# First hand-synchronised version of a whole gated block: layernorm, column-softmax causal cross attention, second layernorm and fake-quantised gated FFN over five engines

A Trainium2 kernel in raw Bass, reviewed for correctness before it was run.

## The reference

~~~python
import numpy as np
import jax
import jax.numpy as jnp
def _softmax(x, axis=-1):
    return jax.nn.softmax(x, axis=axis)
def _gelu(x):
    return jax.nn.gelu(x, approximate=True)
def _silu(x):
    return jax.nn.silu(x)
def _sigmoid(x):
    return jax.nn.sigmoid(x)
def _layernorm(x, axis=-1, eps=1e-05):
    m = jnp.mean(x, axis=axis, keepdims=True)
    v = jnp.var(x, axis=axis, keepdims=True)
    return (x - m) / jnp.sqrt(v + eps)
def _scatter_add(tgt, idx, src, axis=0):
    return tgt.at[idx].add(src)
def _segment_sum(src, seg, n):
    return jax.ops.segment_sum(src, seg, n)
kernel_name = 'mk_flamingo_gated_d1_seqx_r4_978543'
def setup_inputs(seed: int=0):
    np.random.seed(seed)
    _w = jnp.asarray
    def _rec_inputs():
        import jax
        import jax.numpy as jnp
        _rk = jax.random.key(seed)
        x = 7.22e-05 + 1 * jax.random.normal(jax.random.fold_in(_rk, 1), (8, 256, 256), jnp.float32)
        _lenS = 256 - jax.random.randint(jax.random.fold_in(_rk, 7), (8,), 0, max(1, 256 // 4) + 1, jnp.int32)
        _lenS2 = 256 - jax.random.randint(jax.random.fold_in(_rk, 8), (8,), 0, max(1, 256 // 4) + 1, jnp.int32)
        _ctx_1024P = jax.random.normal(jax.random.fold_in(_rk, 11), (8, 16, 256), jnp.float32)
        _ctx_1024c = jax.random.dirichlet(jax.random.fold_in(_rk, 511), 0.3 * jnp.ones((16,), jnp.float32), (8, 256))
        _ctx_1024t = jnp.einsum('bsk,bkd->bsd', _ctx_1024c, _ctx_1024P)
        _ctx_1024t = _ctx_1024t * jax.lax.rsqrt(jnp.mean(jnp.square(_ctx_1024t)) + 1e-12) * 0.953939
        ctx_1024 = 4.13588e-05 + 0.999923 * (_ctx_1024t + 0.3 * jax.random.normal(jax.random.fold_in(_rk, 611), (8, 256, 256), jnp.float32))
        _g = jax.random.normal(jax.random.fold_in(_rk, 9001), (2, 1), jnp.float32)
        _g = jnp.sign(_g) * jnp.maximum(jnp.abs(_g), 1.0) + (_g == 0) * 1.0
        g_xattn = _g[0]
        g_ffn = _g[1]
        return (x, ctx_1024, g_xattn, g_ffn)
    x, ctx_1024, g_xattn, g_ffn = _rec_inputs()
    def _L0_xattn_setup():
        import jax, jax.numpy as jnp
        import numpy as np
        SEQD, EMBD, HEAD = (512, 256, 256)
        BATCH = 4
        key = jax.random.key(seed)
        ks = jax.random.split(key, 6)
        q = jax.random.normal(ks[0], (BATCH, SEQD, EMBD), dtype=jnp.float32)
        k = jax.random.normal(ks[1], (BATCH, SEQD, EMBD), dtype=jnp.float32)
        v = jax.random.normal(ks[2], (BATCH, SEQD, EMBD), dtype=jnp.float32)
        s = 1.0 / np.sqrt(EMBD)
        Wq = jax.random.uniform(ks[3], (HEAD, EMBD), jnp.float32, -s, s)
        Wk = jax.random.uniform(ks[4], (HEAD, EMBD), jnp.float32, -s, s)
        Wv = jax.random.uniform(ks[5], (HEAD, EMBD), jnp.float32, -s, s)
        return {'q': q, 'k': k, 'v': v, 'Wq': Wq, 'Wk': Wk, 'Wv': Wv}
    _L0_xattn_all = _L0_xattn_setup()
    _L0_xattn_in = {k: v for k, v in _L0_xattn_all.items() if k in ('Wq', 'Wk', 'Wv')}
    del _L0_xattn_all
    def _L0_ffn_setup():
        import jax, jax.numpy as jnp
        import numpy as np
        QMAX = 127.0
        def _ste_round(v):
            return v + jax.lax.stop_gradient(jnp.round(v) - v)
        def _act_fake_quant(x, clip_factor):
            scale = jax.nn.sigmoid(clip_factor) * jnp.max(jnp.abs(x)) / QMAX
            return jnp.clip(_ste_round(x / scale), -QMAX - 1.0, QMAX) * scale
        def _weight_fake_quant(w):
            scale = jnp.max(jnp.abs(w), axis=1, keepdims=True) / QMAX
            return jnp.clip(_ste_round(w / scale), -QMAX - 1.0, QMAX) * scale
        key = jax.random.key(seed)
        k1, k2, k3, k4 = jax.random.split(key, 4)
        B, S, H, I = (8, 2048, 256, 704)
        return {'x': jax.random.normal(k1, (B, S, H), dtype=jnp.float32), 'clip_x': jnp.full((1,), 4.0, dtype=jnp.float32), 'clip_down': jnp.full((1,), 4.0, dtype=jnp.float32), 'w_gate': jax.random.normal(k2, (I, H), dtype=jnp.float32) * 0.02, 'w_up': jax.random.normal(k3, (I, H), dtype=jnp.float32) * 0.02, 'w_down': jax.random.normal(k4, (H, I), dtype=jnp.float32) * 0.02}
    _L0_ffn_all = _L0_ffn_setup()
    _L0_ffn_in = {k: v for k, v in _L0_ffn_all.items() if k in ('clip_x', 'clip_down', 'w_gate', 'w_up', 'w_down')}
    del _L0_ffn_all
    return {'x': x, 'ctx_1024': ctx_1024, 'g_xattn': g_xattn, 'g_ffn': g_ffn, 'L0_xattn_Wq': _L0_xattn_in['Wq'], 'L0_xattn_Wk': _L0_xattn_in['Wk'], 'L0_xattn_Wv': _L0_xattn_in['Wv'], 'L0_ffn_clip_x': _L0_ffn_in['clip_x'], 'L0_ffn_clip_down': _L0_ffn_in['clip_down'], 'L0_ffn_w_gate': _L0_ffn_in['w_gate'], 'L0_ffn_w_up': _L0_ffn_in['w_up'], 'L0_ffn_w_down': _L0_ffn_in['w_down']}
def reference(x, ctx_1024, g_xattn, g_ffn, L0_xattn_Wq, L0_xattn_Wk, L0_xattn_Wv, L0_ffn_clip_x, L0_ffn_clip_down, L0_ffn_w_gate, L0_ffn_w_up, L0_ffn_w_down):
    import jax
    import jax.numpy as jnp
    def _L0_xattn_ref(q, k, v, Wq, Wk, Wv):
        import jax, jax.numpy as jnp
        import numpy as np
        SEQD, EMBD, HEAD = (512, 256, 256)
        BATCH = 4
        seqd = q.shape[1]
        qh = jnp.einsum('bse,he->bsh', q, Wq)
        kh = jnp.einsum('bse,he->bsh', k, Wk)
        vh = jnp.einsum('bse,he->bsh', v, Wv)
        scores = jnp.einsum('bqh,bkh->bqk', qh, kh) / jnp.sqrt(jnp.float32(HEAD))
        causal = jnp.tril(jnp.ones((seqd, seqd), dtype=bool))
        scores = jnp.where(causal, scores, -jnp.inf)
        probs = jax.nn.softmax(scores, axis=1)
        return jnp.einsum('bqk,bkh->bqh', probs, vh)
    def _L0_ffn_ref(x, clip_x, clip_down, w_gate, w_up, w_down):
        import jax, jax.numpy as jnp
        import numpy as np
        QMAX = 127.0
        def _ste_round(v):
            return v + jax.lax.stop_gradient(jnp.round(v) - v)
        def _act_fake_quant(x, clip_factor):
            scale = jax.nn.sigmoid(clip_factor) * jnp.max(jnp.abs(x)) / QMAX
            return jnp.clip(_ste_round(x / scale), -QMAX - 1.0, QMAX) * scale
        def _weight_fake_quant(w):
            scale = jnp.max(jnp.abs(w), axis=1, keepdims=True) / QMAX
            return jnp.clip(_ste_round(w / scale), -QMAX - 1.0, QMAX) * scale
        xq = _act_fake_quant(x, clip_x[0])
        gate = jnp.einsum('bsh,ih->bsi', xq, _weight_fake_quant(w_gate))
        up = jnp.einsum('bsh,ih->bsi', xq, _weight_fake_quant(w_up))
        h = _act_fake_quant(jax.nn.silu(gate) * up, clip_down[0])
        return jnp.einsum('bsi,hi->bsh', h, _weight_fake_quant(w_down))
    x = x + jnp.tanh(g_xattn[0]) * _L0_xattn_ref(_layernorm(x, axis=-1), ctx_1024, ctx_1024, L0_xattn_Wq, L0_xattn_Wk, L0_xattn_Wv)
    x = x + jnp.tanh(g_ffn[0]) * _L0_ffn_ref(_layernorm(x, axis=-1), L0_ffn_clip_x, L0_ffn_clip_down, L0_ffn_w_gate, L0_ffn_w_up, L0_ffn_w_down)
    return x
_drawn_inputs = setup_inputs
def setup_inputs(seed=0):
    import zlib
    import numpy as np
    out = dict(_drawn_inputs(seed))
    spreads = {}
    factors = {}
    for name, (base, spread) in spreads.items():
        noise = np.random.default_rng([zlib.crc32(name.encode()), seed]).standard_normal(out[name].shape)
        drawn = base * np.exp(spread * noise) if base else spread * noise
        out[name] = jnp.asarray(drawn.astype(out[name].dtype))
    for name, factor in factors.items():
        out[name] = (out[name] * factor).astype(out[name].dtype)
    return out
~~~

## The kernel

A first version; none has passed the check yet.

The kernel computes the whole block on one core in raw Bass, with one semaphore per producer step and ping-pong buffers by batch parity. `Wq` and `Wk` are folded into one matrix. Scores are built transposed, so the softmax over queries runs along the free axis, and its normaliser is folded into the value rows. Quantisation of the gate and up weights is hidden inside the attention loop. The FFN runs on integer-valued bf16 operands, rounded through int16, with all scales applied afterwards. The 64-row remainder of the hidden dimension is packed so that both token halves share one 128-partition slot.

~~~python
from contextlib import ExitStack
import concourse.bass as bass
from concourse import mybir
P = 128
F32 = mybir.dt.float32
BF16 = mybir.dt.bfloat16
I16 = mybir.dt.int16
ALU = mybir.AluOpType
ACT = mybir.ActivationFunctionType
AX = mybir.AxisListType
QMAX = 127.0
LN_EPS = 1e-5
MASKED = -1e30
def at_least(engine, sem, value):
    if not isinstance(value, int) or value > 0:
        engine.wait_ge(sem, value)
def wait_alone(engine, sem, value, met):
    if not isinstance(value, int):
        engine.wait_ge(*met)
    engine.wait_ge(sem, value)
def gated_block(nc, x, ctx_in, g_xattn, g_ffn, Wq, Wk, Wv, clip_x, clip_down, w_gate, w_up, w_down, out):
    B, S, D = x.shape
    I = w_gate.shape[0]
    KT = D // P
    QT = S // P
    NT = B * QT
    HALF = B * S // 2
    CH = 512
    FULL = I // P
    REST = I - FULL * P
    SLOTS = FULL + 1
    assert S == 256 and D == 256 and REST == P // 2 and B % 2 == 0 and HALF == 2 * CH
    SCORE_SCALE = float(D) ** -0.5
    x_tiles = x.rearrange("b (t p) d -> p (b t) d", p=P)
    ctx_tiles = ctx_in.rearrange("b (t p) d -> p (b t) d", p=P)
    out_tiles = out.rearrange("b (t p) d -> p (b t) d", p=P).rearrange("p (s c) d -> p s c d", s=2)
    with ExitStack() as stack:
        def sb(name, shape, dt=F32):
            return stack.enter_context(nc.sbuf_tensor(name, shape, dt))
        def sem(name):
            return stack.enter_context(nc.semaphore(name))
        xs = sb("xs", [P, NT, D])
        ctx_nat = [sb(f"ctx_nat{p}", [P, QT, D]) for p in range(2)]
        wq_sb = sb("wq_sb", [P, KT, D])
        wk_sb = sb("wk_sb", [P, KT, D])
        wv_sb = sb("wv_sb", [P, KT, D])
        wgu = sb("wgu", [P, SLOTS, 2, D])
        wd = sb("wd", [P, KT, SLOTS * P])
        scalars = sb("scalars", [P, 4])
        tanh_g = sb("tanh_g", [P, 2])
        exp_clip = sb("exp_clip", [P, 2])
        one_exp = sb("one_exp", [P, 2])
        sig_clip = sb("sig_clip", [P, 2])
        clip_scale = sb("clip_scale", [P, 2])
        ident = sb("ident", [P, P])
        ident_bf = sb("ident_bf", [P, P], BF16)
        causal = sb("causal", [P, P], BF16)
        ones = sb("ones", [P, P])
        minus_half = sb("minus_half", [P, QT])
        a_sb = sb("a_sb", [P, KT, D])
        wvT = sb("wvT", [P, KT, D])
        bn1 = sb("bn1", [P, QT, 6])
        bn2 = sb("bn2", [P, QT, 6])
        mv1 = [sb(f"mv1_{p}", [P, QT, 2]) for p in range(2)]
        mv2 = [sb(f"mv2_{p}", [P, QT, 2]) for p in range(2)]
        var1 = [sb(f"var1_{p}", [P, QT]) for p in range(2)]
        var2 = [sb(f"var2_{p}", [P, QT]) for p in range(2)]
        rstd1 = [sb(f"rstd1_{p}", [P, QT]) for p in range(2)]
        rstd2 = [sb(f"rstd2_{p}", [P, QT]) for p in range(2)]
        xn = [sb(f"xn{p}", [P, QT, D]) for p in range(2)]
        xnT = [sb(f"xnT{p}", [P, KT, S]) for p in range(2)]
        ctxT = [sb(f"ctxT{p}", [P, KT, S]) for p in range(2)]
        uT = [sb(f"uT{p}", [P, KT, S]) for p in range(2)]
        neg_max = [sb(f"neg_max{p}", [P, QT]) for p in range(2)]
        row_sum = [sb(f"row_sum{p}", [P, QT]) for p in range(2)]
        inv_sum = [sb(f"inv_sum{p}", [P, QT]) for p in range(2)]
        probs0 = [sb(f"probs0_{p}", [P, S]) for p in range(2)]
        probs1 = [sb(f"probs1_{p}", [P, P]) for p in range(2)]
        vh = [sb(f"vh{p}", [P, QT, D]) for p in range(2)]
        xn2 = [sb(f"xn2_{p}", [P, QT, D]) for p in range(2)]
        xn2T = sb("xn2T", [P, KT, B * S])
        xmax = sb("xmax", [P, B])
        wmax = sb("wmax", [P, SLOTS, 2])
        wscale = sb("wscale", [P, SLOTS, 2])
        winv = sb("winv", [P, SLOTS, 2])
        wgu_i16 = sb("wgu_i16", [P, 2, 2, D], I16)
        wgu_q = sb("wgu_q", [P, SLOTS, 2, D], BF16)
        wdmax = sb("wdmax", [P, KT])
        wdscale = sb("wdscale", [P, KT])
        wdinv = sb("wdinv", [P, KT])
        wd_i16 = sb("wd_i16", [P, KT, SLOTS * P], I16)
        wd_q = sb("wd_q", [P, KT, SLOTS * P], BF16)
        wguT = sb("wguT", [P, SLOTS, 2, KT, P], BF16)
        wdT = sb("wdT", [P, SLOTS, D], BF16)
        wd_diag = sb("wd_diag", [P, KT, P])
        wd_row = sb("wd_row", [P, D])
        col_max = sb("col_max", [P, 2])
        one_max = sb("one_max", [1, 2])
        act_scale = sb("act_scale", [P, 2])
        act_inv = sb("act_inv", [P, 2])
        gu_scale = sb("gu_scale", [P, SLOTS, 2])
        xq_i16 = sb("xq_i16", [P, KT, B * S], I16)
        xq = sb("xq", [P, KT, B * S], BF16)
        silu = [sb(f"silu{p}", [P, HALF]) for p in range(2)]
        unit_scale = [sb(f"unit_scale{p}", [P, 1]) for p in range(2)]
        hid = sb("hid", [P, 2 * FULL + 1, HALF])
        hmax = sb("hmax", [P, 2 * FULL + 1])
        out_scale = sb("out_scale", [P, D])
        hq_i16 = [sb(f"hq_i16_{p}", [P, 2 * FULL + 1, P], I16) for p in range(2)]
        hq = [sb(f"hq{p}", [P, 2 * FULL + 1, P], BF16) for p in range(2)]
        ffn = [sb(f"ffn{p}", [P, 2, D]) for p in range(2)]
        res = [sb(f"res{p}", [P, 2, D]) for p in range(2)]
        ps = stack.enter_context(nc.psum_tensor("ps", [P, 8, CH], F32))
        XT, CT, U, SC, VH, OUT, X2T, MISC = range(8)
        def bank(n):
            return ps[:, n, :]
        def bank2(n):
            return ps[:, n, :].rearrange("p (t d) -> p t d", t=2)
        qkv_in = sem("qkv_in")
        scalars_in = sem("scalars_in")
        x_in = [sem(f"x_in{p}") for p in range(2)]
        c_in = [sem(f"c_in{p}") for p in range(2)]
        wgu_in = sem("wgu_in")
        wd_in = sem("wd_in")
        zeroed = sem("zeroed")
        consts = sem("consts")
        tanh_done = sem("tanh_done")
        exp_clip_done = sem("exp_clip_done")
        clip_step = sem("clip_step")
        wv_tr = sem("wv_tr")
        a_mm = sem("a_mm")
        wvT_ready = sem("wvT_ready")
        a_ready = sem("a_ready")
        bn1_done = sem("bn1_done")
        mv1_done = sem("mv1_done")
        var1_done = sem("var1_done")
        rstd1_done = sem("rstd1_done")
        xn_ready = sem("xn_ready")
        tr_done = sem("tr_done")
        xnT_ready = sem("xnT_ready")
        ctxT_ready = sem("ctxT_ready")
        u_done = sem("u_done")
        uT_ready = sem("uT_ready")
        scores_done = sem("scores_done")
        max_done = sem("max_done")
        exp_done = sem("exp_done")
        inv_sum_done = sem("inv_sum_done")
        vh_done = sem("vh_done")
        vh_ready = sem("vh_ready")
        attn_done = sem("attn_done")
        x1_done = sem("x1_done")
        bn2_done = sem("bn2_done")
        mv2_done = sem("mv2_done")
        var2_done = sem("var2_done")
        rstd2_done = sem("rstd2_done")
        xn2_ready = sem("xn2_ready")
        tr2_done = sem("tr2_done")
        xn2T_ready = sem("xn2T_ready")
        xmax_done = sem("xmax_done")
        wmax_done = sem("wmax_done")
        wscale_done = sem("wscale_done")
        winv_done = sem("winv_done")
        wint_done = sem("wint_done")
        wgu_q_done = [sem(f"wgu_q_done{p}") for p in range(2)]
        wdmax_done = sem("wdmax_done")
        wdscale_done = sem("wdscale_done")
        wdinv_done = sem("wdinv_done")
        wdint_done = sem("wdint_done")
        wd_q_done = sem("wd_q_done")
        wgu_tr = sem("wgu_tr")
        wguT_ready = sem("wguT_ready")
        wd_tr = sem("wd_tr")
        wdT_ready = sem("wdT_ready")
        wd_diag_done = sem("wd_diag_done")
        wd_row_mm = sem("wd_row_mm")
        wd_row_ready = sem("wd_row_ready")
        col_max_done = sem("col_max_done")
        max_turned = sem("max_turned")
        one_max_done = sem("one_max_done")
        max_spread = sem("max_spread")
        act_scale_done = sem("act_scale_done")
        act_inv_done = sem("act_inv_done")
        gu_scale_done = sem("gu_scale_done")
        xq_int_done = [sem(f"xq_int_done{p}") for p in range(2)]
        xq_ready = sem("xq_ready")
        gate_done = sem("gate_done")
        up_done = sem("up_done")
        silu_done = sem("silu_done")
        unit_scale_done = sem("unit_scale_done")
        hid_done = sem("hid_done")
        hmax_done = sem("hmax_done")
        out_scale_done = sem("out_scale_done")
        hq_int_act = sem("hq_int_act")
        hq_int_dve = sem("hq_int_dve")
        hq_ready = sem("hq_ready")
        down_done = sem("down_done")
        ffn_done = sem("ffn_done")
        res_done = sem("res_done")
        stored = [sem(f"stored{p}") for p in range(2)]
        block = stack.enter_context(nc.Block())
        @block.sync
        def _(sp):
            def load_x(b, j, p):
                at_least(sp, x_in[p], 16 * j)
                sp.dma_start(xs[:, bass.ds(QT * b, QT), :], x_tiles[:, bass.ds(QT * b, QT), :]).then_inc(x_in[p], 16)
            def load_ctx(b, j, p):
                at_least(sp, tr_done, b - 1)
                sp.dma_start(ctx_nat[p][:], ctx_tiles[:, bass.ds(QT * b, QT), :]).then_inc(c_in[p], 16)
            load_x(0, 0, 0)
            sp.dma_start(wk_sb[:], Wk.rearrange("(t p) d -> p t d", p=P)).then_inc(qkv_in, 16)
            load_ctx(0, 0, 0)
            load_x(1, 0, 1)
            load_ctx(1, 0, 1)
            for n, w in enumerate((w_gate, w_up)):
                sp.dma_start(wgu[:, 0:FULL, n, :],
                             w[0:FULL * P, :].rearrange("(t p) d -> p t d", p=P)).then_inc(wgu_in, 16)
                for q in range(2):
                    sp.dma_start(wgu[q * REST:(q + 1) * REST, FULL, n, :], w[FULL * P:I, :]).then_inc(wgu_in, 16)
            with sp.Fori(1, B // 2) as j:
                for p in range(2):
                    load_x(2 * j + p, j, p)
                    load_ctx(2 * j + p, j, p)
            wd_rows = w_down.rearrange("(t p) i -> p t i", p=P)
            sp.dma_start(wd[:, :, 0:I], wd_rows).then_inc(wd_in, 16)
            sp.dma_start(wd[:, :, I:SLOTS * P], wd_rows[:, :, FULL * P:I]).then_inc(wd_in, 16)
            def store(c, k, p):
                sp.wait_ge(res_done, c + 1)
                sp.dma_start(out_tiles[:, :, bass.ds(c, 1), :].rearrange("p s c d -> p s (c d)"),
                             res[p][:]).then_inc(stored[p], 16)
            with sp.Fori(0, 4) as k:
                for p in range(2):
                    store(2 * k + p, k, p)
            for p in range(2):
                sp.wait_ge(stored[p], 16 * 4)
        @block.gpsimd
        def _(pool):
            nc.gpsimd.memset(ident[:], 0.0).then_inc(zeroed, 1)
            nc.gpsimd.memset(causal[:], 0.0).then_inc(zeroed, 1)
            nc.gpsimd.memset(minus_half[:], -0.5).then_inc(consts, 1)
            nc.gpsimd.memset(ones[:], 1.0).then_inc(consts, 1)
            pool.wait_ge(zeroed, 2)
            nc.gpsimd.affine_select(out=ident[:], in_=ident[:], compare_op=ALU.not_equal, fill=1.0, base=0,
                                    pattern=[[-1, P]], channel_multiplier=1).then_inc(consts, 1)
            nc.gpsimd.affine_select(out=causal[:], in_=causal[:], compare_op=ALU.is_ge, fill=MASKED, base=0,
                                    pattern=[[1, P]], channel_multiplier=-1).then_inc(consts, 1)
            pool.wait_ge(consts, 4)
            nc.gpsimd.tensor_copy(ident_bf[:], ident[:]).then_inc(consts, 1)
            def rstd(b, p, var_done, var, dst, done):
                pool.wait_ge(var_done, b + 1)
                nc.gpsimd.tensor_tensor(dst[p][:], var[p][:], minus_half[:], ALU.pow).then_inc(done, 1)
            def weight_ints(s, p):
                pool.wait_ge(wint_done, s + 1)
                nc.gpsimd.tensor_copy(wgu_q[:, bass.ds(s, 1), :, :].rearrange("p s n d -> p (s n d)"),
                                      wgu_i16[:, p, :, :].rearrange("p n d -> p (n d)")).then_inc(wgu_q_done[p], 1)
            rstd(0, 0, var1_done, var1, rstd1, rstd1_done)
            rstd(1, 1, var1_done, var1, rstd1, rstd1_done)
            with pool.Fori(0, B // 2 - 1) as j:
                for p in range(2):
                    b = 2 * j + p
                    rstd(b + 2, p, var1_done, var1, rstd1, rstd1_done)
                    rstd(b, p, var2_done, var2, rstd2, rstd2_done)
                    weight_ints(b, p)
            rstd(B - 2, 0, var2_done, var2, rstd2, rstd2_done)
            pool.wait_ge(wdint_done, KT)
            nc.gpsimd.tensor_copy(wd_q[:], wd_i16[:]).then_inc(wd_q_done, 1)
            rstd(B - 1, 1, var2_done, var2, rstd2, rstd2_done)
            def add_residual(c, k, p):
                pool.wait_ge(ffn_done, c + 1)
                at_least(pool, stored[p], 16 * k)
                x1 = xs[:].rearrange("p (s c) d -> p s c d", s=2)[:, :, bass.ds(c, 1), :]
                nc.gpsimd.tensor_tensor(res[p][:], ffn[p][:], x1.rearrange("p s c d -> p s (c d)"),
                                        ALU.add).then_inc(res_done, 1)
            for p in range(2):
                add_residual(p, 0, p)
            with pool.Fori(1, 4) as k:
                for p in range(2):
                    add_residual(2 * k + p, k, p)
        @block.tensor
        def _(pe):
            def transposes(b, j, p):
                pe.wait_ge(xn_ready, b + 1)
                at_least(pe, xnT_ready, b)
                for e in range(KT):
                    for t in range(QT):
                        nc.tensor.transpose(bank2(XT)[:, e, t * P:(t + 1) * P], xn[p][:, t, e * P:(e + 1) * P],
                                            ident[:])
                pe.wait_ge(c_in[p], 16 * (j + 1))
                at_least(pe, ctxT_ready, b)
                for e in range(KT):
                    for t in range(QT):
                        last = nc.tensor.transpose(bank2(CT)[:, e, t * P:(t + 1) * P],
                                                   ctx_nat[p][:, t, e * P:(e + 1) * P], ident[:])
                last.then_inc(tr_done, 1)
            def project_queries(b, p):
                pe.wait_ge(xnT_ready, b + 1)
                at_least(pe, uT_ready, b)
                for f in range(KT):
                    for e in range(KT):
                        last = nc.tensor.matmul(bank2(U)[:, f, :], a_sb[:, e, f * P:(f + 1) * P], xnT[p][:, e, :],
                                                start=(e == 0), stop=(e == KT - 1))
                last.then_inc(u_done, 1)
            def scores(b, p):
                pe.wait_ge(uT_ready, b + 1)
                pe.wait_ge(ctxT_ready, b + 1)
                at_least(pe, exp_done, b)
                for k, (c0, n) in enumerate(((0, S), (S, P))):
                    for f in range(KT):
                        nc.tensor.matmul(bank(SC)[:, c0:c0 + n], ctxT[p][:, f, k * P:(k + 1) * P],
                                         uT[p][:, f, k * P:S], start=(f == 0), stop=False)
                    last = nc.tensor.matmul(bank(SC)[:, c0:c0 + P], ident_bf[:], causal[:], start=False, stop=True)
                last.then_inc(scores_done, 1)
            def values(b, p):
                pe.wait_ge(ctxT_ready, b + 1)
                at_least(pe, vh_ready, b)
                for k in range(QT):
                    for e in range(KT):
                        last = nc.tensor.matmul(bank2(VH)[:, k, :], ctxT[p][:, e, k * P:(k + 1) * P], wvT[:, e, :],
                                                start=(e == 0), stop=(e == KT - 1))
                last.then_inc(vh_done, 1)
            def attend(b, p):
                pe.wait_ge(exp_done, b + 1)
                pe.wait_ge(vh_ready, b + 1)
                at_least(pe, x1_done, b)
                nc.tensor.matmul(bank2(OUT)[:, 0, :], probs0[p][:, 0:P], vh[p][:, 0, :], start=True, stop=True)
                nc.tensor.matmul(bank2(OUT)[:, 1, :], probs0[p][:, P:S], vh[p][:, 0, :], start=True, stop=False)
                nc.tensor.matmul(bank2(OUT)[:, 1, :], probs1[p][:], vh[p][:, 1, :], start=False,
                                 stop=True).then_inc(attn_done, 1)
            def transposes2(b, p):
                pe.wait_ge(xn2_ready, b + 1)
                at_least(pe, xn2T_ready, b)
                for e in range(KT):
                    for t in range(QT):
                        last = nc.tensor.transpose(bank2(X2T)[:, e, t * P:(t + 1) * P],
                                                   xn2[p][:, t, e * P:(e + 1) * P], ident[:])
                last.then_inc(tr2_done, 1)
            pe.wait_ge(consts, 5)
            pe.wait_ge(qkv_in, 16 * 3)
            for h in range(KT):
                for e in range(KT):
                    last = nc.tensor.transpose(bank2(MISC)[:, e, h * P:(h + 1) * P], wv_sb[:, h, e * P:(e + 1) * P],
                                               ident[:])
            last.then_inc(wv_tr, 1)
            for e in range(KT):
                for h in range(KT):
                    last = nc.tensor.matmul(bank2(U)[:, e, :], wq_sb[:, h, e * P:(e + 1) * P], wk_sb[:, h, :],
                                            start=(h == 0), stop=(h == KT - 1))
            last.then_inc(a_mm, 1)
            transposes(0, 0, 0)
            pe.wait_ge(a_ready, 1)
            project_queries(0, 0)
            scores(0, 0)
            transposes(1, 0, 1)
            pe.wait_ge(wvT_ready, 1)
            values(0, 0)
            project_queries(1, 1)
            with pe.Fori(0, B // 2 - 1) as j:
                for p in range(2):
                    b = 2 * j + p
                    attend(b, p)
                    scores(b + 1, 1 - p)
                    transposes(b + 2, j + 1, p)
                    values(b + 1, 1 - p)
                    project_queries(b + 2, p)
                    transposes2(b, p)
            attend(B - 2, 0)
            scores(B - 1, 1)
            values(B - 1, 1)
            for p in range(2):
                pe.wait_ge(wgu_q_done[p], SLOTS // 2)
            pe.wait_ge(uT_ready, B)
            for n, bk in enumerate((XT, CT, U)):
                view = ps[:, bk, :].bitcast(BF16).rearrange("p (s n k i) -> p s n k i", s=2, n=2, k=KT)
                for s in range(2):
                    for g in range(2):
                        for k in range(KT):
                            last = nc.tensor.transpose(view[:, s, g, k, :],
                                                       wgu_q[:, 2 * n + s, g, k * P:(k + 1) * P], ident_bf[:])
                last.then_inc(wgu_tr, 1)
            transposes2(B - 2, 0)
            attend(B - 1, 1)
            pe.wait_ge(wd_q_done, 1)
            for n, bk in enumerate((SC, MISC)):
                view = ps[:, bk, :].bitcast(BF16)[:, 0:3 * D].rearrange("p (s h) -> p s h", s=3)
                for s in range(3):
                    i0 = (3 * n + s) * P
                    for t in range(KT):
                        last = nc.tensor.transpose(view[:, s, t * P:(t + 1) * P], wd_q[:, t, i0:i0 + P], ident_bf[:])
                last.then_inc(wd_tr, 1)
            pe.wait_ge(wd_diag_done, 1)
            nc.tensor.matmul(bank(VH)[:, 0:D], ones[:], wd_diag[:].rearrange("p t i -> p (t i)"), start=True,
                             stop=True).then_inc(wd_row_mm, 1)
            transposes2(B - 1, 1)
            def spread_max(n, bk):
                pe.wait_ge(col_max_done, n + 1)
                nc.tensor.transpose(ps[0:1, bk, 0:P], col_max[:, n:n + 1], ident[:]).then_inc(max_turned, 1)
                pe.wait_ge(one_max_done, n + 1)
                nc.tensor.matmul(ps[:, bk, P:P + 1], ones[0:1, :], one_max[0:1, n:n + 1], start=True,
                                 stop=True).then_inc(max_spread, 1)
            spread_max(0, OUT)
            pe.wait_ge(wguT_ready, 3)
            pe.wait_ge(wd_row_ready, 1)
            pe.wait_ge(act_scale_done, 1)
            pe.wait_ge(wdT_ready, 2)
            pe.wait_ge(xn2T_ready, B)
            def hidden(i, n, half):
                for g, (free, done) in enumerate(((silu_done, gate_done), (hid_done, up_done))):
                    at_least(pe, free, n - 1)
                    for c in range(2):
                        if isinstance(n, int) and g == 0:
                            pe.wait_ge(xq_ready, 2 * half + c + 1)
                        for k in range(KT):
                            col = (2 * half + c) * CH
                            last = nc.tensor.matmul(
                                bank(4 * half + 2 * g + c),
                                wguT[:, bass.ds(i, 1), g, k, :].rearrange("p s i -> p (s i)"),
                                xq[:, k, col:col + CH], start=(k == 0), stop=(k == KT - 1))
                    last.then_inc(done, 1)
            for half in range(2):
                hidden(0, half, half)
            with pe.Fori(1, FULL) as i:
                for half in range(2):
                    hidden(i, 2 * i + half, half)
            for g, (free, done) in enumerate(((silu_done, gate_done), (hid_done, up_done))):
                pe.wait_ge(free, 2 * FULL - 1)
                for c in range(2):
                    for half in range(2):
                        rows = slice(half * REST, (half + 1) * REST)
                        for k in range(KT):
                            col = (2 * half + c) * CH
                            last = nc.tensor.matmul(ps[rows, 2 * g + c, :], wguT[:, FULL, g, k, rows],
                                                    xq[:, k, col:col + CH], start=(k == 0), stop=(k == KT - 1))
                last.then_inc(done, 1)
            pe.wait_ge(hid_done, 2 * FULL)
            spread_max(1, 7)
            def down(c, p):
                pe.wait_ge(hq_ready, c + 1)
                at_least(pe, ffn_done, c - 1)
                for half in range(2):
                    dst = bank(2 * p + half)[:, 0:D]
                    for i in range(FULL):
                        nc.tensor.matmul(dst, hq[p][:, 2 * i + half, :], wdT[:, i, :], start=(i == 0), stop=False)
                    rows = slice(half * REST, (half + 1) * REST)
                    last = nc.tensor.matmul(dst, hq[p][rows, 2 * FULL, :], wdT[rows, FULL, :], start=False, stop=True)
                last.then_inc(down_done, 1)
            for p in range(2):
                down(p, p)
            with pe.Fori(1, 4) as k:
                for p in range(2):
                    down(2 * k + p, p)
        @block.scalar
        def _(act):
            act.dma_start(wq_sb[:], Wq.rearrange("(t p) d -> p t d", p=P)).then_inc(qkv_in, 16)
            act.dma_start(wv_sb[:], Wv.rearrange("(t p) d -> p t d", p=P)).then_inc(qkv_in, 16)
            for n, s in enumerate((g_xattn, g_ffn, clip_x, clip_down)):
                act.dma_start(scalars[:, n:n + 1], s.rearrange("(a b) -> a b", a=1).to_broadcast([P, 1])).then_inc(
                    scalars_in, 16)
            def xnT_out(b, p):
                act.wait_ge(tr_done, b + 1)
                nc.scalar.copy(xnT[p][:], bank2(XT)).then_inc(xnT_ready, 1)
            def ctxT_out(b, p):
                act.wait_ge(tr_done, b + 1)
                nc.scalar.copy(ctxT[p][:], bank2(CT)).then_inc(ctxT_ready, 1)
            def uT_out(b, p):
                act.wait_ge(u_done, b + 1)
                nc.scalar.copy(uT[p][:], bank2(U)).then_inc(uT_ready, 1)
            def exponentials(b, p):
                act.wait_ge(max_done, b + 1)
                nc.scalar.activation(probs0[p][:], bank(SC)[:, 0:S], ACT.Exp, bias=neg_max[p][:, 0:1],
                                     accum_out=row_sum[p][:, 0:1])
                nc.scalar.activation(probs1[p][:], bank(SC)[:, S:S + P], ACT.Exp, bias=neg_max[p][:, 1:2],
                                     accum_out=row_sum[p][:, 1:2]).then_inc(exp_done, 1)
            def values_out(b, p):
                act.wait_ge(vh_done, b + 1)
                act.wait_ge(inv_sum_done, b + 1)
                for k in range(QT):
                    last = nc.scalar.activation(vh[p][:, k, :], bank2(VH)[:, k, :], ACT.Copy,
                                                scale=inv_sum[p][:, k:k + 1])
                last.then_inc(vh_ready, 1)
            def xn2T_out(b, p):
                wait_alone(act, tr2_done, b + 1, (scalars_in, 16))
                nc.scalar.copy(xn2T[:, :, bass.ds(b * S, S)], bank2(X2T)).then_inc(xn2T_ready, 1)
            def weight_ints(s, j, p):
                act.wait_ge(winv_done, s + 1)
                wait_alone(act, wgu_q_done[p], j, (scalars_in, 16))
                for g in range(2):
                    last = nc.scalar.activation(wgu_i16[:, p, g, :],
                                                wgu[:, bass.ds(s, 1), g, :].rearrange("p s d -> p (s d)"), ACT.Copy,
                                                scale=winv[:, bass.ds(s, 1), g])
                last.then_inc(wint_done, 1)
            act.wait_ge(scalars_in, 16 * 4)
            nc.scalar.activation(tanh_g[:], scalars[:, 0:2], ACT.Tanh).then_inc(tanh_done, 1)
            nc.scalar.activation(exp_clip[:], scalars[:, 2:4], ACT.Exp, scale=-1.0).then_inc(exp_clip_done, 1)
            act.wait_ge(wv_tr, 1)
            act.wait_ge(tanh_done, 1)
            nc.scalar.activation(wvT[:], bank2(MISC), ACT.Copy, scale=tanh_g[:, 0:1]).then_inc(wvT_ready, 1)
            act.wait_ge(a_mm, 1)
            nc.scalar.activation(a_sb[:], bank2(U), ACT.Copy, scale=SCORE_SCALE).then_inc(a_ready, 1)
            xnT_out(0, 0)
            ctxT_out(0, 0)
            uT_out(0, 0)
            xnT_out(1, 1)
            exponentials(0, 0)
            ctxT_out(1, 1)
            values_out(0, 0)
            uT_out(1, 1)
            with act.Fori(0, B // 2 - 1) as j:
                for p in range(2):
                    b = 2 * j + p
                    xnT_out(b + 2, p)
                    exponentials(b + 1, 1 - p)
                    ctxT_out(b + 2, p)
                    values_out(b + 1, 1 - p)
                    uT_out(b + 2, p)
                    xn2T_out(b, p)
                    weight_ints(b, j, p)
            exponentials(B - 1, 1)
            values_out(B - 1, 1)
            act.wait_ge(wdinv_done, 1)
            for t in range(KT):
                nc.scalar.activation(wd_i16[:, t, :], wd[:, t, :], ACT.Copy, scale=wdinv[:, t:t + 1]).then_inc(
                    wdint_done, 1)
            for n, bk in enumerate((XT, CT, U)):
                act.wait_ge(wgu_tr, n + 1)
                nc.scalar.copy(wguT[:, 2 * n:2 * n + 2].rearrange("p s n k i -> p (s n k i)"),
                               ps[:, bk, :].bitcast(BF16)).then_inc(wguT_ready, 1)
            xn2T_out(B - 2, 0)
            for n, bk in enumerate((SC, MISC)):
                act.wait_ge(wd_tr, n + 1)
                nc.scalar.copy(wdT[:, 3 * n:3 * n + 3, :].rearrange("p s h -> p (s h)"),
                               ps[:, bk, :].bitcast(BF16)[:, 0:3 * D]).then_inc(wdT_ready, 1)
            act.wait_ge(wd_row_mm, 1)
            nc.scalar.copy(wd_row[:], bank(VH)[:, 0:D]).then_inc(wd_row_ready, 1)
            xn2T_out(B - 1, 1)
            act.wait_ge(act_inv_done, 1)
            for c in (1, 3):
                act.wait_ge(xn2T_ready, B)
                nc.scalar.activation(xq_i16[:, :, c * CH:(c + 1) * CH], xn2T[:, :, c * CH:(c + 1) * CH], ACT.Copy,
                                     scale=act_inv[:, 0:1]).then_inc(xq_int_done[1], 1)
            def silu_unit(i, n, half):
                nc.scalar.copy(unit_scale[half][:], gu_scale[:, bass.ds(i, 1), 0]).then_inc(unit_scale_done, 1)
                at_least(act, hid_done, n - 1)
                act.wait_ge(gate_done, n + 1)
                act.wait_ge(unit_scale_done, n + 1)
                nc.scalar.activation(silu[half][:], ps[:, 4 * half:4 * half + 2, :].rearrange("p c n -> p (c n)"),
                                     ACT.Silu, scale=unit_scale[half][:]).then_inc(silu_done, 1)
            act.wait_ge(gu_scale_done, 1)
            for half in range(2):
                silu_unit(0, half, half)
            with act.Fori(1, FULL) as i:
                for half in range(2):
                    silu_unit(i, 2 * i + half, half)
            silu_unit(FULL, 2 * FULL, 0)
            act.wait_ge(act_inv_done, 2)
            def hidden_ints(c, p):
                at_least(act, hq_ready, c - 1)
                act.wait_ge(act_inv_done, 2)
                nc.scalar.activation(hq_i16[p][:, 0:ACT_SLOTS, :], hid[:, 0:ACT_SLOTS, bass.ds(c * P, P)], ACT.Copy,
                                     scale=act_inv[:, 1:2]).then_inc(hq_int_act, 1)
            for p in range(2):
                hidden_ints(p, p)
            with act.Fori(1, 4) as k:
                for p in range(2):
                    hidden_ints(2 * k + p, p)
        @block.vector
        def _(dve):
            def stats1(b, j, p):
                wait_alone(dve, x_in[p], 16 * (j + 1), (x_in[p], 16))
                for t in range(QT):
                    last = nc.vector.bn_stats(bn1[:, t, :],
                                              xs[:, bass.ds(QT * b + t, 1), :].rearrange("p t d -> p (t d)"))
                last.then_inc(bn1_done, 1)
            def variance1(b, p):
                for t in range(QT):
                    last = nc.vector.bn_aggr(mv1[p][:, t, :], bn1[:, t, :])
                last.then_inc(mv1_done, 1)
                dve.wait_ge(mv1_done, b + 1)
                nc.vector.tensor_scalar(var1[p][:], mv1[p][:, :, 1], LN_EPS, None, ALU.add).then_inc(var1_done, 1)
            def apply1(b, p):
                dve.wait_ge(rstd1_done, b + 1)
                at_least(dve, tr_done, b - 1)
                for t in range(QT):
                    last = nc.vector.tensor_scalar(xn[p][:, t, :],
                                                   xs[:, bass.ds(QT * b + t, 1), :].rearrange("p t d -> p (t d)"),
                                                   mv1[p][:, t, 0:1], rstd1[p][:, t:t + 1], ALU.subtract, ALU.mult)
                last.then_inc(xn_ready, 1)
            def row_max(b, p):
                dve.wait_ge(scores_done, b + 1)
                nc.vector.tensor_reduce(neg_max[p][:, 0:1], bank(SC)[:, 0:S], AX.X, ALU.max, negate=True)
                nc.vector.tensor_reduce(neg_max[p][:, 1:2], bank(SC)[:, S:S + P], AX.X, ALU.max,
                                        negate=True).then_inc(max_done, 1)
            def invert_sum(b, p):
                dve.wait_ge(exp_done, b + 1)
                nc.vector.reciprocal(inv_sum[p][:], row_sum[p][:]).then_inc(inv_sum_done, 1)
            def residual(b):
                dve.wait_ge(attn_done, b + 1)
                rows = xs[:, bass.ds(QT * b, QT), :]
                nc.vector.tensor_tensor(rows, bank2(OUT), rows, ALU.add).then_inc(x1_done, 1)
            def stats2(b, p):
                for t in range(QT):
                    last = nc.vector.bn_stats(bn2[:, t, :],
                                              xs[:, bass.ds(QT * b + t, 1), :].rearrange("p t d -> p (t d)"))
                last.then_inc(bn2_done, 1)
            def variance2(b, p):
                for t in range(QT):
                    last = nc.vector.bn_aggr(mv2[p][:, t, :], bn2[:, t, :])
                last.then_inc(mv2_done, 1)
                dve.wait_ge(mv2_done, b + 1)
                nc.vector.tensor_scalar(var2[p][:], mv2[p][:, :, 1], LN_EPS, None, ALU.add).then_inc(var2_done, 1)
            def apply2(b, p):
                dve.wait_ge(rstd2_done, b + 1)
                for t in range(QT):
                    last = nc.vector.tensor_scalar(xn2[p][:, t, :],
                                                   xs[:, bass.ds(QT * b + t, 1), :].rearrange("p t d -> p (t d)"),
                                                   mv2[p][:, t, 0:1], rstd2[p][:, t:t + 1], ALU.subtract, ALU.mult)
                last.then_inc(xn2_ready, 1)
            def largest2(b, p):
                dve.wait_ge(xn2_ready, b + 1)
                nc.vector.tensor_reduce(xmax[:, bass.ds(b, 1)], xn2[p][:].rearrange("p t d -> p (t d)"), AX.X,
                                        ALU.max, apply_absolute_value=True).then_inc(xmax_done, 1)
            def weight_scales(s):
                dve.wait_ge(wgu_in, 16 * 6)
                here = (slice(None), bass.ds(s, 1), slice(None))
                nc.vector.tensor_reduce(wmax[here].rearrange("p s n -> p (s n)"),
                                        wgu[:, bass.ds(s, 1), :, :].rearrange("p s n d -> p (s n) d"), AX.X, ALU.max,
                                        apply_absolute_value=True).then_inc(wmax_done, 1)
                dve.wait_ge(wmax_done, s + 1)
                nc.vector.tensor_scalar(wscale[here], wmax[here], 1.0 / QMAX, None, ALU.mult).then_inc(wscale_done, 1)
                dve.wait_ge(wscale_done, s + 1)
                nc.vector.reciprocal(winv[here], wscale[here]).then_inc(winv_done, 1)
            for p in range(2):
                stats1(p, 0, p)
                dve.wait_ge(bn1_done, p + 1)
                variance1(p, p)
                apply1(p, p)
            dve.wait_ge(exp_clip_done, 1)
            nc.vector.tensor_scalar(one_exp[:], exp_clip[:], 1.0, None, ALU.add).then_inc(clip_step, 1)
            dve.wait_ge(clip_step, 1)
            nc.vector.reciprocal(sig_clip[:], one_exp[:]).then_inc(clip_step, 1)
            dve.wait_ge(clip_step, 2)
            nc.vector.tensor_scalar(clip_scale[:], sig_clip[:], 1.0 / QMAX, None, ALU.mult).then_inc(clip_step, 1)
            row_max(0, 0)
            invert_sum(0, 0)
            with dve.Fori(0, B // 2 - 1) as j:
                for p in range(2):
                    b = 2 * j + p
                    stats1(b + 2, j + 1, p)
                    dve.wait_ge(bn1_done, b + 3)
                    residual(b)
                    variance1(b + 2, p)
                    apply1(b + 2, p)
                    dve.wait_ge(x1_done, b + 1)
                    row_max(b + 1, 1 - p)
                    stats2(b, p)
                    dve.wait_ge(bn2_done, b + 1)
                    invert_sum(b + 1, 1 - p)
                    variance2(b, p)
                    apply2(b, p)
                    largest2(b, p)
                    weight_scales(b)
            residual(B - 2)
            dve.wait_ge(x1_done, B - 1)
            row_max(B - 1, 1)
            stats2(B - 2, 0)
            dve.wait_ge(bn2_done, B - 1)
            invert_sum(B - 1, 1)
            variance2(B - 2, 0)
            dve.wait_ge(wd_in, 16 * 2)
            nc.vector.tensor_reduce(wdmax[:], wd[:], AX.X, ALU.max, apply_absolute_value=True).then_inc(wdmax_done, 1)
            dve.wait_ge(wdmax_done, 1)
            nc.vector.tensor_scalar(wdscale[:], wdmax[:], 1.0 / QMAX, None, ALU.mult).then_inc(wdscale_done, 1)
            dve.wait_ge(wdscale_done, 1)
            nc.vector.reciprocal(wdinv[:], wdscale[:]).then_inc(wdinv_done, 1)
            apply2(B - 2, 0)
            largest2(B - 2, 0)
            for t in range(KT):
                last = nc.vector.tensor_scalar(wd_diag[:, t, :], ident[:], wdscale[:, t:t + 1], None, ALU.mult)
            last.then_inc(wd_diag_done, 1)
            residual(B - 1)
            dve.wait_ge(x1_done, B)
            stats2(B - 1, 1)
            dve.wait_ge(bn2_done, B)
            variance2(B - 1, 1)
            apply2(B - 1, 1)
            largest2(B - 1, 1)
            def global_scale(n, bk, parts, parts_done, count):
                dve.wait_ge(parts_done, count)
                nc.vector.tensor_reduce(col_max[:, n:n + 1], parts, AX.X, ALU.max).then_inc(col_max_done, 1)
                dve.wait_ge(max_turned, n + 1)
                nc.vector.tensor_reduce(one_max[0:1, n:n + 1], ps[0:1, bk, 0:P], AX.X, ALU.max).then_inc(
                    one_max_done, 1)
                dve.wait_ge(max_spread, n + 1)
                dve.wait_ge(clip_step, 3)
                nc.vector.tensor_scalar(act_scale[:, n:n + 1], ps[:, bk, P:P + 1], clip_scale[:, n:n + 1], None,
                                        ALU.mult).then_inc(act_scale_done, 1)
                dve.wait_ge(act_scale_done, n + 1)
                nc.vector.reciprocal(act_inv[:, n:n + 1], act_scale[:, n:n + 1]).then_inc(act_inv_done, 1)
            global_scale(0, OUT, xmax[:], xmax_done, B)
            dve.wait_ge(act_inv_done, 1)
            dve.wait_ge(xn2T_ready, B)
            for c in (0, 1, 2, 3):
                cols = (slice(None), slice(None), slice(c * CH, (c + 1) * CH))
                if c % 2 == 0:
                    nc.vector.tensor_scalar(xq_i16[cols], xn2T[cols], act_inv[:, 0:1], None, ALU.mult).then_inc(
                        xq_int_done[0], 1)
                dve.wait_ge(xq_int_done[c % 2], c // 2 + 1)
                nc.vector.tensor_scalar(xq[cols], xq_i16[cols], QMAX, -QMAX - 1, ALU.min, ALU.max).then_inc(
                    xq_ready, 1)
                if c == 0:
                    nc.vector.tensor_scalar(gu_scale[:], wscale[:], act_scale[:, 0:1], None, ALU.mult).then_inc(
                        gu_scale_done, 1)
            def product(i, n, half):
                dve.wait_ge(up_done, n + 1)
                dve.wait_ge(silu_done, n + 1)
                nc.vector.scalar_tensor_tensor(
                    out=hid[:, bass.ds(n, 1), :].rearrange("p s n -> p (s n)"),
                    in0=ps[:, 4 * half + 2:4 * half + 4, :].rearrange("p c n -> p (c n)"),
                    scalar=gu_scale[:, bass.ds(i, 1), 1], in1=silu[half][:], op0=ALU.mult,
                    op1=ALU.mult).then_inc(hid_done, 1)
            def largest_hidden(n):
                dve.wait_ge(hid_done, n + 1)
                nc.vector.tensor_reduce(hmax[:, bass.ds(n, 1)],
                                        hid[:, bass.ds(n, 1), :].rearrange("p s n -> p (s n)"), AX.X, ALU.max,
                                        apply_absolute_value=True).then_inc(hmax_done, 1)
            dve.wait_ge(gu_scale_done, 1)
            product(0, 0, 0)
            product(0, 1, 1)
            largest_hidden(0)
            with dve.Fori(1, FULL) as i:
                for half in range(2):
                    product(i, 2 * i + half, half)
                    largest_hidden(2 * i + half - 1)
            product(FULL, 2 * FULL, 0)
            largest_hidden(2 * FULL - 1)
            largest_hidden(2 * FULL)
            global_scale(1, 7, hmax[:], hmax_done, 2 * FULL + 1)
            dve.wait_ge(wd_row_ready, 1)
            dve.wait_ge(tanh_done, 1)
            nc.vector.tensor_scalar(out_scale[:], wd_row[:], act_scale[:, 1:2], tanh_g[:, 1:2], ALU.mult,
                                    ALU.mult).then_inc(out_scale_done, 1)
            dve.wait_ge(act_inv_done, 2)
            def hidden_ints(c, p):
                at_least(dve, down_done, c - 1)
                nc.vector.tensor_scalar(hq_i16[p][:, ACT_SLOTS:, :], hid[:, ACT_SLOTS:, bass.ds(c * P, P)],
                                        act_inv[:, 1:2], None, ALU.mult).then_inc(hq_int_dve, 1)
                dve.wait_ge(hq_int_dve, c + 1)
                dve.wait_ge(hq_int_act, c + 1)
                nc.vector.tensor_scalar(hq[p][:], hq_i16[p][:], QMAX, -QMAX - 1, ALU.min, ALU.max).then_inc(
                    hq_ready, 1)
            def scale_out(c, p):
                dve.wait_ge(down_done, c + 1)
                at_least(dve, res_done, c - 1)
                for half in range(2):
                    last = nc.vector.tensor_tensor(ffn[p][:, half, :], bank(2 * p + half)[:, 0:D], out_scale[:], ALU.mult)
                last.then_inc(ffn_done, 1)
            dve.wait_ge(out_scale_done, 1)
            hidden_ints(0, 0)
            hidden_ints(1, 1)
            scale_out(0, 0)
            with dve.Fori(1, 4) as k:
                hidden_ints(2 * k, 0)
                scale_out(2 * k - 1, 1)
                hidden_ints(2 * k + 1, 1)
                scale_out(2 * k, 0)
            scale_out(7, 1)
ACT_SLOTS = 7
_INS = ["x", "ctx_1024", "g_xattn", "g_ffn", "L0_xattn_Wq", "L0_xattn_Wk", "L0_xattn_Wv", "L0_ffn_clip_x",
        "L0_ffn_clip_down", "L0_ffn_w_gate", "L0_ffn_w_up", "L0_ffn_w_down"]
def kernel(**inputs):
    import numpy as np
    import concourse.bacc as bacc
    from concourse.bass_utils import run_bass_kernel_spmd
    nc = bacc.Bacc("TRN2", target_bir_lowering=False, num_devices=1)
    arrays, args = {}, []
    for name in _INS:
        a = np.ascontiguousarray(inputs[name])
        arrays[f"in_{name}"] = a
        args.append(nc.dram_tensor(f"in_{name}", a.shape, mybir.dt.from_np(a.dtype), kind="ExternalInput").ap())
    shape = np.shape(inputs["x"])
    out = nc.dram_tensor("out_0", shape, F32, kind="ExternalOutput").ap()
    gated_block(nc, *args, out)
    r = run_bass_kernel_spmd(nc, [arrays], core_ids=[0])
    return r.results[0]["out_0"]
~~~

## The check

The check is the build for the chip, then a run in the instruction-level simulator with its race detector on. The run must end, and the outputs must be finite and agree with the reference within bounds. The ways it can end:

A. it passes
B. a data race: two accesses to the same memory (SBUF, PSUM or DRAM) that nothing orders, a PSUM bank conflict among them
C. a semaphore race: a wait that different increments can meet, or an increment or clear that is not ordered with a wait and can change what the wait sees
D. deadlock or hang: instructions wait on each other for ever, whether the build finds the cycle, the simulator stops, or the run times out
E. NaN or inf turns up in an output or on the way
F. wrong values: finite, but they differ from the reference by more than the check allows
G. a read of memory that was never written or still holds another tile's data, or an access out of bounds
H. the build refuses the kernel: no space, an operand or instruction that the hardware rules do not allow, or a check of the builder such as low-precision accumulation
I. the chip stops the program with an error

## The review, before the run

**Attention loop.** In trip `b`, PE runs attend(b), scores(b+1), transposes(b+2), values(b+1), project(b+2), transposes2(b).
- XT, CT, U, SC, VH, OUT and X2T each wait for their last reader: `xnT_ready`, `ctxT_ready`, `uT_ready`, `exp_done`, `vh_ready`, `x1_done`, `xn2T_ready`. ACT reads SC only after `max_done`, so DVE and ACT never share that bank.
- `xn[p]` is guarded by `at_least(dve, tr_done, b - 1)`, and `ctx_nat[p]` by the same count on SP.
- `xn2[p]` has no direct guard against transposes2(b-2). However, `residual(b)` waits for `attn_done` b+1, and attend(b) follows transposes2(b-2) in PE order. Safe.
- `probs`, `vh`, `ctxT`, `uT`, `neg_max`, `row_sum`, `inv_sum`, `var*` and `rstd*` close through similar chains.
- DVE read-after-write is always waited for: `bn1_done`, `mv1_done`, `x1_done`, `xn2_ready`, `wscale_done`.

**Progress.** Pool's trip `b` ends on `wint_done`, which needs ACT's last step and DVE's `winv_done`. All of these come from trip `b` of the other engines, so there is no cycle. In the drain, Pool does rstd2(6) before waiting for `wdint_done`. DVE issues `wdinv` before apply2(6). PE reaches `wd_q_done` only after attend(7). Each wait has an earlier producer.

**Counts.**
- Six trips fill the six weight slots, giving three increments on each `wgu_q_done[p]`, which matches `SLOTS // 2`.
- `wgu_in` has 6 DMAs against a wait of 96. `qkv_in` has 3 against 48, and `wd_in` 2 against 32.
- `hmax_done` reaches 11. `x_in`, `c_in` and `stored` are chained per parity.
- The `(scalars_in, 16)` wait could be met by any of four DMAs, but ACT has already waited for 64.

**Bank hand-over to the FFN.** Weight transposes reuse XT, CT and U after `uT_ready` 8, and SC and MISC after `exp_done` 8 and `wvT_ready`. `hidden` starts only after `wguT_ready`, `wdT_ready`, `wd_row_ready`, `act_scale_done` and `xn2T_ready`, which covers all eight banks.

**FFN.** Gate banks wait for `silu_done` n-1 and up banks for `hid_done` n-1. The remainder unit waits for 9, meaning unit 8, the last user of banks 0–3. `spread_max(1, 7)` waits for `hid_done` 10. In the tail, `hq`, `hq_i16`, `ffn` and `res` are each two deep, with waits at c-1 or `16 * k`. down(2) needs `ffn_done` 1, and scale_out(0) precedes hidden_ints(2).

**PSUM bits.** The second score group's start clears the bank's bits after the first group and its mask are complete, so no partial sum is lost (the Trainium skill, "PSUM — Partial Sum Buffer"). The mask writes only part of the first group's columns; on the chip the stop flag has no effect. The remainder matmuls start on disjoint quadrants.

**Layout and initialisation.** Slot 5 of `wgu` and columns 704–767 of `wd` hold duplicated remainder rows, so all 128 partitions are written. Hidden rows 64–127 of slot 10 meet `wdT[rows, FULL]` correctly. The mask keeps q ≥ k, and block (k1, q0) is rightly skipped.

**Numerics.** Each softmax row contains its maximum, so the sum is at least 1. Integer products stay exact in fp32 (127·127·256 < 2^24). Multiplying by a reciprocal may flip rare rounding ties, and the FFN term is small beside the residual.

**Least trusted: space and operand forms.** Large tensors take 210,432 bytes per partition. About 42 small ones add roughly 1.6 KB at 32-byte granularity, for about 212,000. The Trainium skill, "SBUF — State Buffer", gives about 208 KiB usable, or 212,992. It fits, but 64-byte padding would not. Register-addressed scales such as `winv[:, bass.ds(s, 1), g]` and merges of size-1 strided dimensions also rely on the builder.

Chances: A 0.54, B 0.08, C 0.07, D 0.05, E 0.02, F 0.07, G 0.03, H 0.12, I 0.02.

Forecast: A

## The result

The version passed the check.

## Why

The version built, ran to the end with the race detector on, and agreed with the reference. No earlier try and no run with a part left out is shown. The reasons below are therefore read from the code, and each slip named is not run.

**Reused PSUM banks in the attention loop.** PE refills SC only after `at_least(pe, exp_done, b)`, and ACT reads SC only after `max_done`, so PE, DVE and ACT take turns there. `xn2[p]` has no guard of its own. `residual(b)` waits for `attn_done` b+1, and PE issues `attend(b)` after `transposes2(b - 2)`, so the old readers are finished before `apply2(b, p)` writes. A second chain covers the same buffer: on Pool, the `rstd2` step of batch b comes after `weight_ints(b - 2)`, which waits for `wint_done`, and ACT gives that increment only after `xn2T_out(b - 2)`, which waits for `tr2_done`.

**Two score groups in one bank.** The second group's start clears the bank's written-bits. By then the first group and its mask are complete, because the mask matmul stands inside the `for k` loop. Had both masks been moved after both groups, the first mask would on the chip have overwritten scores instead of adding to them, giving wrong values without an error.

**Bank hand-over to the FFN.** The waits on `wguT_ready` 3, `wdT_ready` 2, `wd_row_ready`, `act_scale_done` and `xn2T_ready` cover the last readers of all eight banks. The remainder unit reuses banks 0–3, whose last user is unit 8, and `pe.wait_ge(free, 2 * FULL - 1)` waits for nine units. A wait for eight would have let PE write while unit 8 was still being read. `spread_max(1, 7)` writes bank 7, which unit 9 read, and `pe.wait_ge(hid_done, 2 * FULL)` requires that unit.

**Tail buffers.** `ffn[p]`, `res[p]`, `hq[p]` and `hq_i16[p]` are each two deep. Their waits (`res_done` c-1, `stored[p]` 16·k, `down_done` c-1, `hq_ready` c-1) each ask for the use two steps back. For `ffn[p]`, `res[p]` and `hq_i16[p]`, a wait for one use fewer would let a buffer be overwritten under its reader. `hq[p]` is also covered by `scale_out(c - 2)`, which waits for `down_done` c-1 earlier in DVE's order.

**Counts.** The loop makes 3 × 2 = 6 trips and there are 6 weight slots, so each `wgu_q_done[p]` reaches 3. Semaphores shared by several DMAs (`qkv_in`, `wgu_in`, `wd_in`, `scalars_in`) guard data only at their full count. The early `scalars_in` 16 waits come after ACT has already waited for 64.

**Packed remainder.** Rows 64–127 of slot 5 in `wgu` and columns 704–767 of `wd` are loaded with copies of the remainder. The upper half thus holds real weights and real scales, and nothing unwritten is read. Without the second load, and with the `wgu_in` wait lowered to match, half of slot 5 would be NaN in the simulator.

**Numbers.** Quantised values lie in −128..127 and are exact in bf16. The larger contraction has 704 terms: 128·127·704 = 11,444,224, below 2^24 = 16,777,216. Both FFN matmuls therefore accumulate exact integers in fp32.

**Space.** The large tensors come to 210,432 bytes per partition, plus roughly 1,570 for the small ones if each is padded to a multiple of 32 bytes, and the build accepted them.

**Not settled.** The result does not give the remaining SBUF margin or the error against the bound. Nor does it show whether the fp32-to-int16 conversion rounds ties as `jnp.round` does, or merely closely enough for the check.

## On a chip

The Trainium skill, "ScalarE: Activation LUTs", measures `Exp` on trn2 as off by up to 165 ULP, and a small shift before quantisation could move a value to the next integer. How the chip rounds the fp32-to-int16 writes is settled by nothing shown.

## The review in hindsight

The forecast was right. What decided it was following each bank and buffer to its last reader, above all the unguarded `xn2[p]`, closed through `attn_done` and PE order, and the hand-over of all eight banks to the FFN. The drain was also walked in the order of Pool, DVE and PE, which addressed the deadlock question; ACT's order there was not written out.

There are two real gaps in the numerics. The exactness bound "127·127·256 < 2^24" covers only the gate and up contraction. The down projection sums 704 terms, and the bound holds there too, but the review did not work it out. It also took "rounded through int16" for granted: every quantised tensor passes through `wgu_i16`, `wd_i16`, `xq_i16` or `hq_i16`, yet the rounding of that conversion was never raised as a doubt, while the rarer ties from the reciprocals were.

Naming space and operand forms as the least trusted place was reasonable, since by its own estimate the tensors fit with under 1,000 bytes to spare. The build accepted them.

## What to carry to other kernels

When one kernel reuses PSUM banks for a second phase, list the last reader of every bank and find the wait that covers it before the first new write. A buffer without its own guard can still be safe through a chain of other waits and one engine's program order, but reordering that engine's steps can break the chain. Where groups share a bank and quadrant, finish every accumulating matmul of one group before the next group's start. For integer-valued matmuls, check the exactness bound with the longest contraction.
